# Re-scheduling the adjacency slab builds of the second relational layer across the group loop

A Trainium2 kernel in raw Bass, reviewed for correctness before it was run.

## The reference

~~~python
import numpy as np
import jax
import jax.numpy as jnp
def _softmax(x, axis=-1):
    return jax.nn.softmax(x, axis=axis)
def _gelu(x):
    return jax.nn.gelu(x, approximate=True)
def _silu(x):
    return jax.nn.silu(x)
def _sigmoid(x):
    return jax.nn.sigmoid(x)
def _layernorm(x, axis=-1, eps=1e-05):
    m = jnp.mean(x, axis=axis, keepdims=True)
    v = jnp.var(x, axis=axis, keepdims=True)
    return (x - m) / jnp.sqrt(v + eps)
def _scatter_add(tgt, idx, src, axis=0):
    return tgt.at[idx].add(src)
def _segment_sum(src, seg, n):
    return jax.ops.segment_sum(src, seg, n)
kernel_name = 'mk_gnn_preln_d2_gnn_r32_084715'
def setup_inputs(seed: int=0):
    np.random.seed(seed)
    _w = jnp.asarray
    def _rec_inputs():
        import jax
        import jax.numpy as jnp
        _gk = jax.random.key(seed)
        x = -0.000202 + 1 * jax.random.normal(jax.random.fold_in(_gk, 1), (3125, 128), jnp.float32)
        src = jax.random.randint(jax.random.fold_in(_gk, 2), (100000,), 0, 3125, jnp.int32)
        dst = jax.random.randint(jax.random.fold_in(_gk, 3), (100000,), 0, 3125, jnp.int32)
        _o = jnp.argsort(dst, stable=True)
        src = src[_o]
        dst = dst[_o]
        edge_type_200 = jax.random.randint(jax.random.fold_in(_gk, 13), (100000,), 0, 200, jnp.int32)
        edge_weight1 = jax.random.uniform(jax.random.fold_in(_gk, 14), (100000, 1), jnp.float32, 0.0, 0.999998)
        return (x, src, dst, edge_type_200, edge_weight1)
    x, src, dst, edge_type_200, edge_weight1 = _rec_inputs()
    def _L0_gnn_setup():
        import jax, jax.numpy as jnp
        import numpy as np
        N, E, H, O, R, B = (50000, 18750, 128, 128, 200, 8)
        def _rel_layer(h, src, dst, etype, norm, V, comp, loop_w, bias, activation):
            c = comp[etype]
            num_bases, out_dim = (V.shape[0], V.shape[2])
            m = jnp.zeros((src.shape[0], out_dim), h.dtype)
            for b in range(num_bases):
                xb = h @ V[b]
                m = m + c[:, b, None] * xb[src]
            m = m * norm
            agg = jax.ops.segment_sum(m, dst, num_segments=h.shape[0])
            out = agg + bias + h @ loop_w
            return jax.nn.relu(out) if activation else out
        key = jax.random.key(seed)
        ks = jax.random.split(key, 13)
        s = 1.0 / np.sqrt(H).astype(np.float32)
        sb = 1.0 / np.sqrt(B).astype(np.float32)
        return {'feats': jax.random.normal(ks[0], (N, H), jnp.float32), 'src': jax.random.randint(ks[1], (E,), 0, N, jnp.int32), 'dst': jax.random.randint(ks[2], (E,), 0, N, jnp.int32), 'etype': jax.random.randint(ks[3], (E,), 0, R, jnp.int32), 'norm': jax.random.uniform(ks[4], (E, 1), jnp.float32), 'V1': jax.random.normal(ks[5], (B, H, H), jnp.float32) * s, 'comp1': jax.random.normal(ks[6], (R, B), jnp.float32) * sb, 'loop1': jax.random.normal(ks[7], (H, H), jnp.float32) * s, 'bias1': jnp.zeros((H,), jnp.float32), 'V2': jax.random.normal(ks[8], (B, H, O), jnp.float32) * s, 'comp2': jax.random.normal(ks[9], (R, B), jnp.float32) * sb, 'loop2': jax.random.normal(ks[10], (H, O), jnp.float32) * s, 'bias2': jnp.zeros((O,), jnp.float32)}
    _L0_gnn_all = _L0_gnn_setup()
    _L0_gnn_in = {k: v for k, v in _L0_gnn_all.items() if k in ('V1', 'comp1', 'loop1', 'bias1', 'V2', 'comp2', 'loop2', 'bias2')}
    del _L0_gnn_all
    def _L1_gnn_setup():
        import jax, jax.numpy as jnp
        import numpy as np
        N_NODES = 3125
        N_EDGES = 50000
        IN_DIM = 128
        HID_DIM = 128
        def _gcn_norm(edge_index, num_nodes):
            loops = jnp.arange(num_nodes, dtype=edge_index.dtype)
            src = jnp.concatenate([edge_index[0], loops])
            dst = jnp.concatenate([edge_index[1], loops])
            deg = jax.ops.segment_sum(jnp.ones_like(dst, dtype=jnp.float32), dst, num_segments=num_nodes)
            dinv = jnp.where(deg > 0, jax.lax.rsqrt(deg), 0.0)
            norm = dinv[src] * dinv[dst]
            return (src, dst, norm)
        def _gcn_conv(x, W, b, src, dst, norm, num_nodes):
            h = x @ W
            msg = h[src] * norm[:, None]
            out = jax.ops.segment_sum(msg, dst, num_segments=num_nodes)
            return out + b
        key = jax.random.key(seed)
        k_x, k_e, k_w1, k_w2 = jax.random.split(key, 4)
        x = jax.random.normal(k_x, (N_NODES, IN_DIM), dtype=jnp.float32)
        edge_index = jax.random.randint(k_e, (2, N_EDGES), 0, N_NODES, dtype=jnp.int64)
        s1 = 1.0 / np.sqrt(IN_DIM)
        s2 = 1.0 / np.sqrt(HID_DIM)
        W1 = jax.random.uniform(k_w1, (IN_DIM, HID_DIM), jnp.float32, -s1, s1)
        b1 = jnp.zeros((HID_DIM,), jnp.float32)
        W2 = jax.random.uniform(k_w2, (HID_DIM, HID_DIM), jnp.float32, -s2, s2)
        b2 = jnp.zeros((HID_DIM,), jnp.float32)
        return {'x': x, 'edge_index': edge_index, 'W1': W1, 'b1': b1, 'W2': W2, 'b2': b2}
    _L1_gnn_all = _L1_gnn_setup()
    _L1_gnn_in = {k: v for k, v in _L1_gnn_all.items() if k in ('W1', 'b1', 'W2', 'b2')}
    del _L1_gnn_all
    return {'x': x, 'src': src, 'dst': dst, 'edge_type_200': edge_type_200, 'edge_weight1': edge_weight1, 'L0_gnn_V1': _L0_gnn_in['V1'], 'L0_gnn_comp1': _L0_gnn_in['comp1'], 'L0_gnn_loop1': _L0_gnn_in['loop1'], 'L0_gnn_bias1': _L0_gnn_in['bias1'], 'L0_gnn_V2': _L0_gnn_in['V2'], 'L0_gnn_comp2': _L0_gnn_in['comp2'], 'L0_gnn_loop2': _L0_gnn_in['loop2'], 'L0_gnn_bias2': _L0_gnn_in['bias2'], 'L1_gnn_W1': _L1_gnn_in['W1'], 'L1_gnn_b1': _L1_gnn_in['b1'], 'L1_gnn_W2': _L1_gnn_in['W2'], 'L1_gnn_b2': _L1_gnn_in['b2']}
def reference(x, src, dst, edge_type_200, edge_weight1, L0_gnn_V1, L0_gnn_comp1, L0_gnn_loop1, L0_gnn_bias1, L0_gnn_V2, L0_gnn_comp2, L0_gnn_loop2, L0_gnn_bias2, L1_gnn_W1, L1_gnn_b1, L1_gnn_W2, L1_gnn_b2):
    import jax
    import jax.numpy as jnp
    def _L0_gnn_ref(feats, src, dst, etype, norm, V1, comp1, loop1, bias1, V2, comp2, loop2, bias2):
        import jax, jax.numpy as jnp
        import numpy as np
        N, E, H, O, R, B = (50000, 18750, 128, 128, 200, 8)
        def _rel_layer(h, src, dst, etype, norm, V, comp, loop_w, bias, activation):
            c = comp[etype]
            num_bases, out_dim = (V.shape[0], V.shape[2])
            m = jnp.zeros((src.shape[0], out_dim), h.dtype)
            for b in range(num_bases):
                xb = h @ V[b]
                m = m + c[:, b, None] * xb[src]
            m = m * norm
            agg = jax.ops.segment_sum(m, dst, num_segments=h.shape[0])
            out = agg + bias + h @ loop_w
            return jax.nn.relu(out) if activation else out
        h = _rel_layer(feats, src, dst, etype, norm, V1, comp1, loop1, bias1, True)
        h = _rel_layer(h, src, dst, etype, norm, V2, comp2, loop2, bias2, False)
        return h
    def _L1_gnn_ref(x, edge_index, W1, b1, W2, b2):
        import jax, jax.numpy as jnp
        import numpy as np
        N_NODES = 3125
        N_EDGES = 50000
        IN_DIM = 128
        HID_DIM = 128
        def _gcn_norm(edge_index, num_nodes):
            loops = jnp.arange(num_nodes, dtype=edge_index.dtype)
            src = jnp.concatenate([edge_index[0], loops])
            dst = jnp.concatenate([edge_index[1], loops])
            deg = jax.ops.segment_sum(jnp.ones_like(dst, dtype=jnp.float32), dst, num_segments=num_nodes)
            dinv = jnp.where(deg > 0, jax.lax.rsqrt(deg), 0.0)
            norm = dinv[src] * dinv[dst]
            return (src, dst, norm)
        def _gcn_conv(x, W, b, src, dst, norm, num_nodes):
            h = x @ W
            msg = h[src] * norm[:, None]
            out = jax.ops.segment_sum(msg, dst, num_segments=num_nodes)
            return out + b
        n = x.shape[0]
        src, dst, norm = _gcn_norm(edge_index, n)
        h = _gcn_conv(x, W1, b1, src, dst, norm, n)
        h = jax.nn.relu(h)
        return _gcn_conv(h, W2, b2, src, dst, norm, n)
    edge_index = jnp.stack([src, dst])
    h = jnp.maximum(_layernorm(x, axis=-1), 0.0)
    x = x + _L0_gnn_ref(h, src, dst, edge_type_200, edge_weight1, L0_gnn_V1, L0_gnn_comp1, L0_gnn_loop1, L0_gnn_bias1, L0_gnn_V2, L0_gnn_comp2, L0_gnn_loop2, L0_gnn_bias2)
    h = jnp.maximum(_layernorm(x, axis=-1), 0.0)
    x = x + _L1_gnn_ref(h, edge_index, L1_gnn_W1, L1_gnn_b1, L1_gnn_W2, L1_gnn_b2)
    return x
_drawn_inputs = setup_inputs
def setup_inputs(seed=0):
    import zlib
    import numpy as np
    out = dict(_drawn_inputs(seed))
    spreads = {'L0_gnn_bias1': (0.0, 0.1),
     'L0_gnn_bias2': (0.0, 0.483),
     'L1_gnn_b1': (0.0, 0.8),
     'L1_gnn_b2': (0.0, 0.439)}
    factors = {'L1_gnn_W1': 5.214, 'L1_gnn_W2': 3.276}
    for name, (base, spread) in spreads.items():
        noise = np.random.default_rng([zlib.crc32(name.encode()), seed]).standard_normal(out[name].shape)
        drawn = base * np.exp(spread * noise) if base else spread * noise
        out[name] = jnp.asarray(drawn.astype(out[name].dtype))
    for name, factor in factors.items():
        out[name] = (out[name] * factor).astype(out[name].dtype)
    return out
~~~

## The kernel before

This version passed the check below.

Parts that the change does not touch are left out, as marked.

~~~python
from contextlib import ExitStack
import concourse.bass as bass
import numpy as np
from concourse import mybir
ALU = mybir.AluOpType
ACT = mybir.ActivationFunctionType
AX = mybir.AxisListType
F32, F16, BF16, I32 = mybir.dt.float32, mybir.dt.float16, mybir.dt.bfloat16, mybir.dt.int32
P = 128
N, D, E, R, NB = 3125, 128, 100000, 200, 8
GROUPS = -(-N // P)
LAST_ROWS = N - (GROUPS - 1) * P
TILES = 784
RAW = 7
WIN = 16
WPG = P // WIN
WINDOWS = GROUPS * WPG
LAST_WINDOWS = -(-LAST_ROWS // WIN)
SPAN = 6
CHUNK = 16
RING = 4 * CHUNK
CHUNKS = TILES // CHUNK
SRC_BLOCKS = GROUPS
AW = SRC_BLOCKS * WIN
ET = 8
ET_CHUNKS = TILES // ET
RH = R // 2
PAD_DST = 4000
EPS = 1e-5
def after(eng, sem, value):
    if isinstance(value, int) and value <= 0:
        return
    eng.wait_ge(sem, value)
def is_group(g, number):
    return isinstance(g, int) and g == number
class Chain:
    def __init__(self, eng, sem, base=0):
# ... lines 38 to 42 left out
def semaphore(nc, t, ctx, name):
    if t.second_branch and t.numbers:
        return ctx.enter_context(nc.semaphore(name, num=t.numbers.pop()))
    made = ctx.enter_context(nc.semaphore(name))
    if t.first_branch:
        t.numbers.append(made.num)
    return made
def flat(ap):
    return ap.rearrange("p a b -> p (a b)")
def one(ap, g):
    if isinstance(g, int):
        return ap[:, g, :]
    return ap[:, bass.ds(g, 1), :].rearrange("p a b -> p (a b)")
def prepare(nc, io, t):
    x, src, dst, norm = io["x"], io["src"], io["dst"], io["edge_weight1"]
    with ExitStack() as ctx:
        sb = lambda n, s, d: ctx.enter_context(nc.sbuf_tensor("pre_" + n, s, d))
        sem = lambda n: ctx.enter_context(nc.semaphore("pre_" + n))
# ... lines 61 to 80 left out
        ps = lambda n: ctx.enter_context(nc.psum_tensor("pre_" + n, [P, 512], F32))
# ... lines 82 to 175 left out
        def _(dve):
# ... lines 177 to 184 left out
            k.link(ins)
            v.tensor_scalar(rstd[:, :], mv[:, :, 1], EPS, None, ALU.add).then_inc(var_ready, 1)
            dve.wait_ge(dst_in, 48)
            v.tensor_copy(dst_f[:, :, :], raw_dst[:, :, :]).then_inc(dstf_ready, 1)
# ... lines 189 to 206 left out
            dve.wait_ge(first_done, 1)
            k.link(v.tensor_scalar(first[:, :], ps_first[:, 0:WINDOWS], float(TILES - SPAN), None, ALU.min))
            k.link(v.tensor_tensor(vb[:, :, :], first[:, :].unsqueeze(1).to_broadcast(wide),
                                   tile_id[:, :].unsqueeze(2).to_broadcast(wide), ALU.subtract))
            k.link(v.tensor_scalar(vc[:, :, :], vb[:, :, :], 0.0, None, ALU.is_gt))
            k.link(v.scalar_tensor_tensor(out=vc[:, :, :], in0=vb[:, :, :], scalar=float(1 - SPAN), in1=vc[:, :, :],
                                          op0=ALU.is_lt, op1=ALU.add))
# ... lines 214 to 242 left out
            k.link(v.tensor_copy(fb[:, :], ia[:, :]))
            k.link(v.tensor_scalar(t.key[:, :], t.dst[:, :], 32.0, None, ALU.mult))
            k.link(v.scalar_tensor_tensor(out=t.key[:, :], in0=fa[:, :], scalar=16.0, in1=t.key[:, :], op0=ALU.mult, op1=ALU.add))
            k.link(v.scalar_tensor_tensor(out=t.key[:, :], in0=fb[:, :], scalar=-31.0, in1=t.key[:, :], op0=ALU.mult, op1=ALU.add))
# ... lines 247 to 252 left out
            dve.wait_ge(bad_done, 1)
            k.link(v.tensor_scalar(t.slow[:, :], ps_bad[0:1, 0:1], 0.0, None, ALU.is_gt))
class Coefficients:
    def __init__(self, nc, io, t, ctx, name):
        self.nc, self.io, self.t = nc, io, t
        sem = lambda n: semaphore(nc, t, ctx, f"{name}_{n}")
        self.etype = ctx.enter_context(nc.sbuf_tensor(f"{name}_types", [RH, 2, ET * P], I32))
        self.onehot = ctx.enter_context(nc.sbuf_tensor(f"{name}_onehot", [RH, 2, 2, ET * P], BF16))
        self.ps = ctx.enter_context(nc.psum_tensor(f"{name}_ps", [P, 512], F32))
        self.etype_in = [sem("types_in0"), sem("types_in1")]
        self.onehot_ready, self.product_done, self.coef_ready = sem("onehot_ready"), sem("product_done"), sem("coef_ready")
    def load(self, eng, m, s):
        after(eng, self.onehot_ready, m - 1)
        count = ET * P if not isinstance(m, int) else min(ET * P, E - m * ET * P)
        rows = self.io["edge_type_200"].rearrange("(a n) -> a n", a=1)
        eng.dma_start(self.etype[:, s, 0:count], rows[:, bass.ds(m * ET * P, count)].to_broadcast([RH, count]))\
           .then_inc(self.etype_in[s], 16)
    def make_onehot(self, eng, m, half_m, s):
        after(eng, self.product_done, m - 1)
        eng.wait_ge(self.etype_in[s], (half_m + 1) * 16)
        for h in range(2):
            ins = self.nc.vector.tensor_scalar(self.onehot[:, s, h, :], self.etype[:, s, :], self.t.type_id[0:RH, h:h + 1],
                                               None, ALU.is_equal)
        ins.then_inc(self.onehot_ready, 1)
    def multiply(self, eng, m, s):
        after(eng, self.coef_ready, m)
        eng.wait_ge(self.onehot_ready, m + 1)
        for e in range(ET):
            for h in range(2):
                for part in range(3):
                    ins = self.nc.tensor.matmul(self.ps[:, e * 2 * NB:(e + 1) * 2 * NB], self.onehot[:, s, h, e * P:(e + 1) * P],
                                                self.t.comp[:, part, h, :], start=(h == 0 and part == 0),
                                                stop=(h == 1 and part == 2))
        ins.then_inc(self.product_done, 1)
    def scale(self, eng, m):
# ... lines 288 to 293 left out
class Finish:
    def __init__(self, nc, t, ctx, name, layer):
        self.nc, self.t, self.layer = nc, t, layer
        sb = lambda n, s, d: ctx.enter_context(nc.sbuf_tensor(f"{name}_{n}", s, d))
        sem = lambda n: semaphore(nc, t, ctx, f"{name}_{n}")
# ... lines 299 to 301 left out
        self.ps_h = ctx.enter_context(nc.psum_tensor(f"{name}_ps_h", [P, 512], F32))
        self.ps_o = ctx.enter_context(nc.psum_tensor(f"{name}_ps_o", [P, 512], F32))
# ... lines 304 to 313 left out
    def hold(self, act, sem, value):
        if isinstance(value, int) and value <= 0:
            return
        act.wait_ge(sem, value)
        act.sem_inc(self.sem_passed, 1)
# ... lines 319 to 328 left out
    def pe_out(self, pe, g):
        t, m = self.t, self.nc.tensor
        after(pe, self.h_new if self.layer == 0 else self.parts_ready, g)
        pe.wait_ge(self.hT_ready, g + 1)
        for b in range(NB):
# ... lines 334 to 353 left out
    def act_hnT(self, act, g):
        self.hold(act, self.w1_done, g)
        self.hold(act, self.hn_turned, g + 1)
        self.nc.scalar.activation(self.hnT[:, :], self.ps_h[:, P:2 * P], ACT.Copy).then_inc(self.hnT_ready, 1)
    def act_parts(self, act, g, rows_dram=None):
        t, s = self.t, self.nc.scalar
        self.hold(act, self.parts_ready, g + 1)
        s.activation(one(t.HP[0], g), self.hp[:, :], ACT.Copy).then_inc(self.parts_kept, 1)
        out = t.S[0][:, bass.ds(g, 1), :, :].rearrange("p a b c -> p (a b) c")
        s.activation(out, self.parts[:, :, :], ACT.Copy).then_inc(self.parts_kept, 1)
        if rows_dram is not None:
            self.hold(act, self.parts_kept, 2 * (g + 1))
            act.dma_start(rows_dram[bass.ds(g * P, P), :], one(t.HP[0], g)).then_inc(self.rows_out, 16)
    def dve_x(self, dve, g):
# ... lines 368 to 375 left out
        self.k.link(v.bn_aggr(self.mv[:, :], self.stats[:, :]))
        v.tensor_scalar(self.roots[:, 0:1], self.mv[:, 1:2], EPS, None, ALU.add)
        v.tensor_scalar(self.roots[:, 1:2], t.deg[:, bass.ds(g, 1)], 1.0, None, ALU.add).then_inc(self.var_ready, 1)
    def dve_norm(self, dve, g):
        t, v, k = self.t, self.nc.vector, self.k
        dve.wait_ge(self.sd_ready, g + 1)
        k.link(v.reciprocal(self.roots[:, :], self.roots[:, :]))
        v.tensor_scalar(t.dinv[:, bass.ds(g, 1)], self.roots[:, 1:2], 1.0, None, ALU.mult)
        k.link(v.tensor_scalar(self.r[:, :], self.xs[:, :], self.mv[:, 0:1], self.roots[:, 0:1], ALU.subtract, ALU.mult))
        v.tensor_scalar(self.hn[:, :], self.r[:, :], 0.0, None, ALU.max).then_inc(self.hn_ready, 1)
    def dve_parts(self, dve, g):
        t, v, k = self.t, self.nc.vector, self.k
        after(dve, self.parts_kept, 2 * g)
        dve.wait_ge(self.w1_done, g + 1)
        k.link(v.tensor_scalar(self.hp[:, :], self.ps_o[:, P:2 * P], self.roots[:, 1:2], None, ALU.mult))
        split(v, k, self.hp, self.r, self.parts, self.parts_ready)
        assert k.count == 8
def split(v, k, whole, r, parts, done):
    k.link(v.tensor_scalar(parts[:, 0, :], whole[:, :], 1.0, None, ALU.mult))
    k.link(v.tensor_tensor(r[:, :], whole[:, :], parts[:, 0, :], ALU.subtract))
    k.link(v.tensor_scalar(parts[:, 1, :], r[:, :], 1.0, None, ALU.mult))
    v.tensor_tensor(parts[:, 2, :], r[:, :], parts[:, 1, :], ALU.subtract).then_inc(done, 1)
def relational_layer(nc, io, t, layer, rows_in, rows_out):
    name = f"rel{layer}"
    with ExitStack() as ctx:
        sb = lambda n, s, d: ctx.enter_context(nc.sbuf_tensor(f"{name}_{n}", s, d))
        sem = lambda n: semaphore(nc, t, ctx, f"{name}_{n}")
        ps = lambda n: ctx.enter_context(nc.psum_tensor(f"{name}_{n}", [P, 512], F32))
        idx = [sb(f"idx{i}", [P, CHUNK], I32) for i in range(2)]
        match = [sb(f"match{i}", [P, SPAN, WIN], F32) for i in range(2)]
        C = [sb(f"C{i}", [P, SPAN, NB, WIN], F32) for i in range(2)]
        Z = [sb(f"Z{i}", [P, P], F32) for i in range(2)]
        fin = Finish(nc, t, ctx, name, layer)
        ps_z = [ps("ps_z0"), ps("ps_z1")]
        ps_t = ps("ps_t")
        idx_ready = sem("idx_ready")
        ring_even, ring_odd = sem("ring_even"), sem("ring_odd")
        z_done, t_done = sem("z_done"), sem("t_done")
        match_ready, c_ready, z_ready, zt_ready = sem("match_ready"), sem("c_ready"), sem("z_ready"), sem("zt_ready")
        passed = sem("waits_passed")
        ring = t.ring
        M = [sb(f"M{i}", [P, SPAN, AW], BF16) for i in range(2)]
        lo = [sb(f"lo{i}", [P, SPAN, P], BF16) for i in range(2)]
        A = sb("A", [P, SRC_BLOCKS, P], F16)
        ps_a = [ps("ps_a0"), ps("ps_a1")]
        m_ready, a_done, a_kept = sem("m_ready"), sem("a_done"), sem("a_kept")
        deg_done, deg_kept, a_out = sem("deg_done"), sem("deg_kept"), sem("a_out")
        co = Coefficients(nc, io, t, ctx, name) if layer == 0 else None
        block = ctx.enter_context(nc.Block())
        AHEAD = 12
        def hold(eng, s, value):
            if isinstance(value, int) and value <= 0:
                return
            eng.wait_ge(s, value)
            eng.sem_inc(passed, 1)
        def groups(eng, body):
            for parity in range(2):
                body(0, parity)
            with eng.Fori(1, 10) as pair:
                for parity in range(2):
                    body(pair, parity)
            for g in range(20, GROUPS):
                body(g // 2, g % 2)
        def slab(pair, parity):
            g = pair * 2 + parity
            if layer == 0:
                return (g, pair) if parity == 0 and not is_group(g, GROUPS - 1) else None
            if is_group(g, GROUPS - 3):
                return GROUPS - 1, pair
            return (g, pair + 1 if is_group(g, GROUPS - 2) else pair) if parity == 1 else None
        def slabs_before(pair, parity):
            if layer == 0:
                return pair + parity
            return pair + 1 if isinstance(pair, int) and pair * 2 + parity > GROUPS - 3 else pair
        def windows(g):
            return LAST_WINDOWS if is_group(g, GROUPS - 1) else WPG
        def chunks_next(pair, parity):
            if layer or parity == 0:
                return 0
            if isinstance(pair, int):
                return min(8, max(0, ET_CHUNKS - AHEAD - 8 * pair))
            return 8
        @block.gpsimd
        def _(pool):
            g_ = nc.gpsimd
            def chunk(c, half_c, s):
                if not isinstance(c, int) or c >= 4:
                    hold(pool, z_done, (c - 2) * 4)
                landed = (ring_even, ring_odd)[s % 2]
                hold(pool, landed, CHUNK * 16 * half_c)
                g_.tensor_copy(idx[s % 2][:, :], t.idx[:, bass.ds(c * CHUNK, CHUNK)]).then_inc(idx_ready, 1)
                hold(pool, idx_ready, c + 1)
                for i in range(CHUNK):
                    g_.indirect_dma_start(ring[:, s * CHUNK + i, :], None, rows_in,
                                          bass.IndirectOffsetOnAxis(ap=idx[s % 2][:, i:i + 1], axis=0)).then_inc(landed, 16)
            for s in range(4):
                chunk(s, s // 2, s)
            with pool.Fori(1, CHUNKS // 4) as m:
                for s in range(4):
                    chunk(m * 4 + s, m * 2 + s // 2, s)
            chunk(CHUNKS - 1, (CHUNKS - 1) // 2, 0)
        if layer == 0:
            @block.sync
            def _(sp):
                for m in range(AHEAD):
                    co.load(sp, m, m % 2)
                def group(pair, parity):
                    for i in range(chunks_next(pair, parity)):
                        co.load(sp, pair * 8 + (AHEAD + i), i % 2)
                groups(sp, group)
        @block.vector
        def _(dve):
            v = nc.vector
            if layer == 0:
                for m in range(AHEAD):
                    co.make_onehot(dve, m, m // 2, m % 2)
                    if m:
                        co.scale(dve, m - 1)
                co.scale(dve, AHEAD - 1)
            regs = [dve.alloc_register(f"{name}_first{i}") for i in range(WPG)]
            more_regs = [dve.alloc_register(f"{name}_slab_first{i}") for i in range(WPG)] if layer == 1 else None
            def build_factors(j, bj, i, start):
                s = i % 2
                after(dve, a_done, bj - 1)
                for k in range(SPAN):
                    tile = bass.ds(start + k, 1)
                    v.tensor_scalar(M[s][:, k, :], t.iota400[:, :], t.win512[:, bass.ds(j, 1)], t.key[:, tile],
                                    ALU.add, ALU.is_equal)
                    ins = v.tensor_scalar(lo[s][:, k, :], t.iota128[:, :], t.src_lo[:, tile], None, ALU.is_equal)
                ins.then_inc(m_ready, 1)
            def match_nodes(j, i, start):
                s = i % 2
                tiles = bass.ds(start, SPAN)
                shape = [P, SPAN, WIN]
                v.scalar_tensor_tensor(out=match[s][:, :, :], in0=t.dst[:, tiles].unsqueeze(2).to_broadcast(shape),
                                       scalar=t.neg_win[:, bass.ds(j, 1)],
                                       in1=t.iota16[:, :].unsqueeze(1).to_broadcast(shape),
                                       op0=ALU.add, op1=ALU.is_equal).then_inc(match_ready, 1)
            def weigh(j, i, start):
                s, tiles = i % 2, bass.ds(start, SPAN)
                after(dve, z_done, j - 1)
                dve.wait_ge(match_ready, j + 1)
                shape = [P, SPAN, NB, WIN]
                v.tensor_tensor(C[s][:, :, :, :], match[s][:, :, :].unsqueeze(2).to_broadcast(shape),
                                t.coef[layer][:, tiles, :].unsqueeze(3).to_broadcast(shape), ALU.mult).then_inc(c_ready, 1)
            def keep_deg(g, order):
                dve.wait_ge(deg_done, order + 1)
                v.tensor_scalar(t.deg[:, bass.ds(g, 1)], fin.ps_h[:, 2 * P:2 * P + 1], 1.0, None, ALU.mult).then_inc(deg_kept, 1)
            def finish(g, pair, parity, i):
                built = slab(pair, parity)
                if i == layer and built:
                    keep_deg(*built)
                if layer == 0:
                    return
                if i == 1:
                    fin.dve_x(dve, g)
                elif i == 3:
                    fin.dve_norm(dve, g)
                elif i == 7:
                    fin.dve_parts(dve, g)
            def group(pair, parity):
                g = pair * 2 + parity
                dve.load(regs, t.first[0:1, bass.ds(g * WPG, WPG)])
                starts = [dve.snap(r, min_val=0, max_val=TILES - SPAN) for r in regs]
                built, built_starts = slab(pair, parity), starts
                if layer == 1 and is_group(g, GROUPS - 3):
                    dve.load(more_regs, t.first[0:1, bass.ds(built[0] * WPG, WPG)])
                    built_starts = [dve.snap(r, min_val=0, max_val=TILES - SPAN) for r in more_regs]
                chunks = chunks_next(pair, parity)
                if layer == 0:
                    made = AHEAD + pair * 8
                    dve.wait_ge(co.coef_ready, min(made, ET_CHUNKS) if isinstance(made, int) else made)
                for i in range(WPG):
                    m = pair * 8 + (AHEAD + i)
                    if i < chunks:
                        co.make_onehot(dve, m, pair * 4 + (AHEAD + i) // 2, i % 2)
                    if i < windows(g):
                        match_nodes(g * WPG + i, i, starts[i])
                    if built:
                        build_factors(built[0] * WPG + i, built[1] * WPG + i, i, built_starts[i])
                    if i < windows(g):
                        weigh(g * WPG + i, i, starts[i])
                    if 0 < i <= chunks:
                        co.scale(dve, m - 1)
                    if not (isinstance(g, int) and g == 0):
                        finish(g - 1, pair - (1 - parity), 1 - parity, i)
                if chunks == WPG:
                    co.scale(dve, pair * 8 + (AHEAD + WPG - 1))
            groups(dve, group)
            for i in range(WPG):
                finish(GROUPS - 1, GROUPS // 2, 0, i)
        @block.tensor
        def _(pe):
            m_ = nc.tensor
            if layer == 0:
                for m in range(AHEAD):
                    co.multiply(pe, m, m % 2)
            regs = [pe.alloc_register(f"{name}_pos{i}") for i in range(SPAN)]
            def turn(g, i):
                j = g * WPG + i
                pe.wait_ge(z_ready, j + 1)
                after(pe, zt_ready, j)
                m_.transpose(ps_t[:, 0:P], Z[i % 2][:, :], t.ident[:, :]).then_inc(t_done, 1)
            def group(pair, parity):
                g = pair * 2 + parity
                is_last, is_first, built = is_group(g, GROUPS - 1), is_group(g, 0), slab(pair, parity)
                after(pe, deg_kept, slabs_before(pair, parity))
                fin.pe_turn(pe, g)
                for i in range(WPG):
                    if i < windows(g):
                        j, s = g * WPG + i, i % 2
                        pe.load(regs, t.pos[0:1, bass.ds(j, 1), 0:SPAN].rearrange("p a b -> p (a b)"))
                        at = [pe.snap(r, min_val=0, max_val=RING - 1) for r in regs]
                        if i == 0:
                            pe.wait_ge(ring_even, (g + 1) * (16 * CHUNK))
                            pe.wait_ge(ring_odd, (g if is_last else g + 1) * (16 * CHUNK))
                        if i == WPG // 2 and not is_last:
                            pe.wait_ge(ring_even, (g + 2) * (16 * CHUNK))
                        after(pe, z_ready, j - 1)
                        pe.wait_ge(c_ready, j + 1)
                        for k in range(SPAN):
                            ins = m_.matmul(ps_z[s][:, 0:P], C[s][:, k, :, :].rearrange("p b w -> p (b w)"), one(ring, at[k]),
                                            start=(k == 0), stop=(k == SPAN - 1))
                        ins.then_inc(z_done, 1)
                    if built:
                        bj, s = built[1] * WPG + i, i % 2
                        after(pe, a_kept, bj - 1)
                        pe.wait_ge(m_ready, bj + 1)
                        for k in range(SPAN):
                            ins = m_.matmul(ps_a[s][:, 0:AW], lo[s][:, k, :], M[s][:, k, :], start=(k == 0), stop=(k == SPAN - 1))
                        ins.then_inc(a_done, 1)
                    if i < chunks_next(pair, parity):
                        co.multiply(pe, pair * 8 + (AHEAD + i), i % 2)
                    if 0 < i <= windows(g):
                        turn(g, i - 1)
                    if layer == 1 and not is_first:
                        if i == 4:
                            pe.wait_ge(fin.hT_ready, g + 1)
# ... lines 614 to 619 left out
                fin.pe_out(pe, g)
                if built:
                    pe.wait_ge(a_kept, (built[1] + 1) * WPG)
                    for b in range(SRC_BLOCKS):
                        ins = m_.matmul(fin.ps_h[:, 2 * P:2 * P + 1], A[:, b, :], t.ones16[:, 0:1],
# ... lines 625 to 631 left out
        def _(act):
# ... lines 633 to 640 left out
            def finish(g, i):
                if layer == 0 and i == 0:
                    fin.act_relu(act, g, rows_out)
                if layer == 1 and i == 1:
                    fin.act_x(act, g)
                if layer == 1 and i == 5:
                    fin.act_hnT(act, g)
                if layer == 1 and i == 7:
                    fin.act_parts(act, g)
            def group(pair, parity):
                g = pair * 2 + parity
                built = slab(pair, parity)
                fin.act_stage(act, g)
                for i in range(WPG):
                    j, s = g * WPG + i, i % 2
                    if i < windows(g):
                        hold(act, z_done, j + 1)
                        hold(act, t_done, j - 1)
                        s_.activation(Z[s][:, :], ps_z[s][:, 0:P], ACT.Copy).then_inc(z_ready, 1)
                    if built:
                        if i == 0:
                            hold(act, deg_done, built[1])
                            hold(act, a_out, built[1] * 16)
                        bj = built[1] * WPG + i
                        hold(act, a_done, bj + 1)
                        s_.activation(A[:, :, i * WIN:(i + 1) * WIN],
                                      ps_a[s][:, 0:AW].rearrange("p (b w) -> p b w", w=WIN), ACT.Copy).then_inc(a_kept, 1)
                    if 0 < i <= windows(g):
                        keep_zt(g, i - 1)
                    if not (isinstance(g, int) and g == 0):
                        finish(g - 1, i)
                if windows(g) == WPG:
                    keep_zt(g, WPG - 1)
                if built:
                    hold(act, a_kept, (built[1] + 1) * WPG)
                    act.dma_start(t.A_dram[bass.ds(built[0], 1), :, :].rearrange("a p n -> (a p) n"),
                                  A[:, :, :].rearrange("p b n -> p (b n)")).then_inc(a_out, 16)
            groups(act, group)
# ... lines 679 to 683 left out
SLOTS = 5
def dense_layer(nc, t, layer, out):
    name = f"gcn{layer}"
    last = layer == 1
    with ExitStack() as ctx:
        sb = lambda n, s, d: ctx.enter_context(nc.sbuf_tensor(f"{name}_{n}", s, d))
        sem = lambda n: semaphore(nc, t, ctx, f"{name}_{n}")
        ps = lambda n: ctx.enter_context(nc.psum_tensor(f"{name}_{n}", [P, 512], F32))
        A = [sb(f"A{s}", [P, SRC_BLOCKS, P], F16) for s in range(SLOTS)]
# ... lines 693 to 717 left out
        def _(pe):
            def group(g, s, m):
# ... lines 720 to 724 left out
                ins.then_inc(agg_done, 1)
                if not last:
                    tail.pe_turn(pe, g - 1, z[(s - 1) % SLOTS])
                    tail.pe_multiply(pe, g - 2)
            slots(pe, group)
            if not last:
                tail.pe_turn(pe, GROUPS - 1, z[(GROUPS - 1) % SLOTS])
                tail.pe_multiply(pe, GROUPS - 2)
                tail.pe_multiply(pe, GROUPS - 1)
        @block.scalar
        def _(act):
            def group(g, s, m):
                if last:
                    tail.store(act, g, z[s], out, z_out[s])
                else:
                    tail.act(act, g)
            slots(act, group)
# ... lines 742 to 745 left out
        def _(dve):
            v = nc.vector
            def group(g, s, m):
                dve.wait_ge(agg_done, g + 1)
                if last:
                    after(dve, z_out[s], m * 16)
                k = Chain(dve, chain, 3 * g if last else 2 * g)
                k.link(v.tensor_reduce(z[s][:, :], ps_g[s][:, 0:3 * P].rearrange("p (c n) -> p n c", c=3), AX.X, ALU.add))
                tail.combine(dve, v, k, g, z[s])
                if not last:
                    tail.dve_split(dve, g - 2)
            slots(dve, group)
            if not last:
                tail.dve_split(dve, GROUPS - 2)
                tail.dve_split(dve, GROUPS - 1)
class DenseTail:
    def __init__(self, nc, t, ctx, name, last):
        self.nc, self.t, self.last = nc, t, last
        sem = lambda n: semaphore(nc, t, ctx, f"{name}_{n}")
        self.z_ready, self.passed = sem("z_ready"), sem("waits_passed")
        self.layer = 1 if last else 0
        if not last:
            sb = lambda n, s, d: ctx.enter_context(nc.sbuf_tensor(f"{name}_{n}", s, d))
            ps = lambda n: ctx.enter_context(nc.psum_tensor(f"{name}_{n}", [P, 512], F32))
# ... lines 770 to 774 left out
    def combine(self, dve, v, k, g, z):
# ... lines 776 to 779 left out
        if self.last:
            k.link(ins)
            v.tensor_tensor(z[:, :], z[:, :], one(t.X, g), ALU.add).then_inc(self.z_ready, 1)
        else:
            ins.then_inc(self.z_ready, 1)
    def pe_turn(self, pe, g, z):
        if isinstance(g, int) and g < 0:
            return
        after(pe, self.zT_ready, g)
        pe.wait_ge(self.z_ready, g + 1)
        self.nc.tensor.transpose(self.ps_t[:, 0:P], z[:, :], self.t.ident[:, :]).then_inc(self.turned, 1)
    def hold(self, act, sem, value):
        if isinstance(value, int) and value <= 0:
            return
        act.wait_ge(sem, value)
        act.sem_inc(self.passed, 1)
    def store(self, act, g, z, out, done):
        rows = LAST_ROWS if isinstance(g, int) and g == GROUPS - 1 else P
        self.hold(act, self.z_ready, g + 1)
        act.dma_start(out[bass.ds(g * P, rows), :], z[0:rows, :]).then_inc(done, 16)
# ... lines 800 to 809 left out
    def pe_multiply(self, pe, g):
        if isinstance(g, int) and g < 0:
            return
        pe.wait_ge(self.zT_ready, g + 1)
        after(pe, self.parts_ready, g)
        self.nc.tensor.matmul(self.ps_o[:, 0:P], self.zT[:, :], self.t.W[3][:, :], start=True, stop=True).then_inc(self.w_done, 1)
    def dve_split(self, dve, g):
        if isinstance(g, int) and g < 0:
            return
        v = self.nc.vector
        after(dve, self.parts_kept, 2 * g)
        dve.wait_ge(self.w_done, g + 1)
        k = Chain(dve, self.chain, 4 * g)
        k.link(v.tensor_scalar(self.hp[:, :], self.ps_o[:, 0:P], self.t.dinv[:, bass.ds(g, 1)], None, ALU.mult))
        split(v, k, self.hp, self.r, self.parts, self.parts_ready)
def any_order_coefficients(nc, io, t):
# ... lines 826 to 848 left out
class AnyOrder:
    def __init__(self, nc, t, ctx, name, rows_in):
        self.nc, self.t, self.rows_in, self.name = nc, t, rows_in, name
        sb = lambda n, s, d: ctx.enter_context(nc.sbuf_tensor(f"{name}_{n}", s, d))
        sem = lambda n: semaphore(nc, t, ctx, f"{name}_{n}")
# ... lines 854 to 858 left out
    def gather(self, pool):
        with pool.Fori(0, GROUPS) as g:
            with pool.Fori(0, TILES) as tile:
# ... lines 862 to 866 left out
                pool.sem_inc(self.passed, 1)
                self.nc.gpsimd.indirect_dma_start(self.rows[:, :], None, self.rows_in,
                                                  bass.IndirectOffsetOnAxis(ap=self.idx[:, 0:1], axis=0)).then_inc(self.landed, 16)
            pool.wait_ge(self.done, (g + 1) * TILES + 1)
# ... lines 871 to 880 left out
def any_order_relational(nc, t, layer, rows_in, rows_out):
    name = f"any_rel{layer}"
    with ExitStack() as ctx:
        ps = lambda n: ctx.enter_context(nc.psum_tensor(f"{name}_{n}", [P, 512], F32))
        C = ctx.enter_context(nc.sbuf_tensor(f"{name}_C", [P, NB, P], F32))
# ... lines 886 to 890 left out
        HB = NB // 2
# ... lines 892 to 917 left out
        def _(act):
            with act.Fori(0, GROUPS) as g:
# ... lines 920 to 922 left out
                if layer == 0:
                    fin.act_relu(act, g, rows_out)
                else:
                    fin.act_x(act, g)
                    fin.act_hnT(act, g)
# ... lines 928 to 930 left out
        def _(dve):
# ... lines 932 to 935 left out
            with dve.Fori(0, GROUPS) as g:
                v.memset(fin.ZT[:, :, :], 0.0).then_inc(way.cleared, 1)
                dve.wait_ge(way.cleared, g + (2 if layer == 0 else 1))
                dve.sem_inc(way.dve_passed, 1)
                with dve.Fori(0, TILES) as tile:
# ... lines 941 to 954 left out
                if layer == 1:
                    fin.dve_x(dve, g)
                    fin.dve_norm(dve, g)
                    fin.dve_parts(dve, g)
                else:
                    dve.wait_ge(fin.out_done, g + 1)
def any_order_gcn(nc, t, layer, rows_in, rows_out, out):
    name = f"any_gcn{layer}"
    last = layer == 1
    with ExitStack() as ctx:
        z = ctx.enter_context(nc.sbuf_tensor(f"{name}_z", [P, P], F32))
        ps_g = ctx.enter_context(nc.psum_tensor(f"{name}_ps_g", [P, 512], F32))
        tail = DenseTail(nc, t, ctx, name, last)
        way = AnyOrder(nc, t, ctx, name, rows_in)
        chain, stored = semaphore(nc, t, ctx, f"{name}_chain"), semaphore(nc, t, ctx, f"{name}_stored")
# ... lines 970 to 978 left out
        def _(pe):
            pe.sem_inc(way.done, 1)
            def group(g):
                with pe.Fori(0, TILES) as tile:
# ... lines 983 to 985 left out
                    nc.tensor.matmul(ps_g[:, 0:P], way.match[:, :], way.rows[:, :], start=True, stop=True).then_inc(way.done, 1)
                if not last:
                    pe.wait_ge(tail.z_ready, g + 1)
                    nc.tensor.transpose(tail.ps_t[:, 0:P], z[:, :], t.ident[:, :]).then_inc(tail.turned, 1)
# ... lines 990 to 993 left out
        def _(act):
            def group(g):
                if last:
                    tail.store(act, g, z, out, stored)
                else:
                    tail.hold(act, tail.turned, g + 1)
                    nc.scalar.activation(tail.zT[:, :], tail.ps_t[:, 0:P], ACT.Relu).then_inc(tail.zT_ready, 1)
# ... lines 1001 to 1007 left out
        def _(dve):
            v = nc.vector
            def group(g):
# ... lines 1011 to 1013 left out
                with dve.Fori(0, TILES) as tile:
# ... lines 1015 to 1018 left out
                    dve.wait_ge(way.sum_ready, n + 1)
                tail.combine(dve, v, Chain(dve, chain, (2 if last else 1) * g), g, z)
                if last:
                    dve.wait_ge(stored, (g + 1) * 16)
                else:
                    dve.wait_ge(tail.w_done, g + 1)
                    v.tensor_scalar(tail.hp[:, :], tail.ps_o[:, 0:P], t.dinv[:, bass.ds(g, 1)], None, ALU.mult)\
                     .then_inc(tail.parts_ready, 1)
                    dve.wait_ge(tail.parts_kept, g + 1)
# ... lines 1028 to 1030 left out
def program(nc, io, out, force_slow=False):
    t = Tensors()
    t.numbers, t.first_branch, t.second_branch = [], False, False
    with ExitStack() as ctx:
        sb = lambda n, s, d: ctx.enter_context(nc.sbuf_tensor(n, s, d))
        dram = lambda n, s, d: nc.dram_tensor(n, s, d, kind="Internal").ap()
# ... lines 1037 to 1057 left out
        right = lambda c, n, s, d: c.enter_context(nc.sbuf_tensor(n, s, d, side="right"))
        left = lambda c, n, s, d: c.enter_context(nc.sbuf_tensor(n, s, d))
        t.HP, t.S = [None, None], [None, None]
        t.first_branch = True
        with nc.If(slow == 0):
            with ExitStack() as parts:
                with ExitStack() as edges:
# ... lines 1065 to 1068 left out
                    t.S[0] = right(parts, "hp0_parts", [P, GROUPS, 3, D], BF16)
                    relational_layer(nc, io, t, 1, t.h2_dram, None)
                t.HP[1] = right(parts, "hp1", [P, GROUPS, D], F32)
                t.S[1] = right(parts, "hp1_parts", [P, GROUPS, 3, D], BF16)
# ... lines 1073 to 1075 left out
        with nc.Else():
            with ExitStack() as parts:
                t.coef = [left(parts, f"any_coef{i}", [P, TILES, NB], F32) for i in range(2)]
                t.HP = [left(parts, f"any_hp{i}", [P, GROUPS, D], F32) for i in range(2)]
                t.S = [left(parts, "any_parts", [P, GROUPS, 3, D], BF16), None]
                any_order_coefficients(nc, io, t)
                any_order_relational(nc, t, 0, t.h1_dram, t.h2_dram)
                any_order_relational(nc, t, 1, t.h2_dram, hp_rows[0])
                any_order_gcn(nc, t, 0, hp_rows[0], hp_rows[1], out)
                any_order_gcn(nc, t, 1, hp_rows[1], None, out)
_INS = ["x", "src", "dst", "edge_type_200", "edge_weight1", "L0_gnn_V1", "L0_gnn_comp1", "L0_gnn_loop1", "L0_gnn_bias1",
        "L0_gnn_V2", "L0_gnn_comp2", "L0_gnn_loop2", "L0_gnn_bias2", "L1_gnn_W1", "L1_gnn_b1", "L1_gnn_W2", "L1_gnn_b2"]
def kernel(**inputs):
# ... lines 1089 to 1094 left out
    for name in _INS:
        a = _np.ascontiguousarray(inputs[name])
        arrays[f"in_{name}_dram"] = a
        io[name] = nc.dram_tensor(f"in_{name}_dram", a.shape, _mybir.dt.from_np(a.dtype), kind="ExternalInput").ap()
    out = nc.dram_tensor("out_0_dram", (N, D), _mybir.dt.float32, kind="ExternalOutput").ap()
    program(nc, io, out)
    r = _run(nc, [arrays], core_ids=[0])
    return r.results[0]["out_0_dram"]
~~~

## The change

The second relational layer builds 13 of the 25 adjacency slabs: the odd ones and slab 24. The change moves each odd slab one group earlier, so even group g builds slab g + 1, and slab 24 is built in group 1 instead of near the end. Slab orders and the count of slabs finished before each group are renumbered to match. The vector engine now loads a second set of window starts whenever layer 1 builds a slab, since the slab is never the current group.

~~~diff
--- before.py
+++ after.py
@@ -437,17 +437,17 @@
             for g in range(20, GROUPS):
                 body(g // 2, g % 2)
         def slab(pair, parity):
             g = pair * 2 + parity
+            if is_group(g, GROUPS - 1):
+                return None
             if layer == 0:
-                return (g, pair) if parity == 0 and not is_group(g, GROUPS - 1) else None
-            if is_group(g, GROUPS - 3):
-                return GROUPS - 1, pair
-            return (g, pair + 1 if is_group(g, GROUPS - 2) else pair) if parity == 1 else None
+                return (g, pair) if parity == 0 else None
+            if is_group(g, 1):
+                return GROUPS - 1, 1
+            return (g + 1, pair if is_group(g, 0) else pair + 1) if parity == 0 else None
         def slabs_before(pair, parity):
-            if layer == 0:
-                return pair + parity
-            return pair + 1 if isinstance(pair, int) and pair * 2 + parity > GROUPS - 3 else pair
+            return pair + parity if layer == 0 or is_group(pair, 0) else pair + (parity + 1)
         def windows(g):
             return LAST_WINDOWS if is_group(g, GROUPS - 1) else WPG
         def chunks_next(pair, parity):
             if layer or parity == 0:
@@ -537,9 +537,9 @@
                 g = pair * 2 + parity
                 dve.load(regs, t.first[0:1, bass.ds(g * WPG, WPG)])
                 starts = [dve.snap(r, min_val=0, max_val=TILES - SPAN) for r in regs]
                 built, built_starts = slab(pair, parity), starts
-                if layer == 1 and is_group(g, GROUPS - 3):
+                if layer == 1 and built:
                     dve.load(more_regs, t.first[0:1, bass.ds(built[0] * WPG, WPG)])
                     built_starts = [dve.snap(r, min_val=0, max_val=TILES - SPAN) for r in more_regs]
                 chunks = chunks_next(pair, parity)
                 if layer == 0:
~~~

## The check

The check is the build for the chip, then a run in the instruction-level simulator with its race detector on. The run must end, and the outputs must be finite and agree with the reference within bounds. The ways it can end:

A. it passes
B. a data race: two accesses to the same memory (SBUF, PSUM or DRAM) that nothing orders, a PSUM bank conflict among them
C. a semaphore race: a wait that different increments can meet, or an increment or clear that is not ordered with a wait and can change what the wait sees
D. deadlock or hang: instructions wait on each other for ever, whether the build finds the cycle, the simulator stops, or the run times out
E. NaN or inf turns up in an output or on the way
F. wrong values: finite, but they differ from the reference by more than the check allows
G. a read of memory that was never written or still holds another tile's data, or an access out of bounds
H. the build refuses the kernel: no space, an operand or instruction that the hardware rules do not allow, or a check of the builder such as low-precision accumulation
I. the chip stops the program with an error

## The review, before the run

GROUPS is 25 (3125 rows, 53 in the last group). `groups` emits pair 0 statically. It then runs `eng.Fori(1, 10)` with a symbolic `pair` for groups 2 to 19, and emits groups 20 to 24 statically.

**Slab table, layer 1, as intended.** Group 0 builds slab 1 with order 0. Group 1 builds slab 24 with order 1. Group 2 builds slab 3 with order 2, and so on to group 22, which builds slab 23 with order 12. That is 13 distinct slabs with dense orders. Layer 0 is unchanged: even slabs 0 to 22, orders 0 to 11.

**`slabs_before`.** Groups 0, 1, 2, 3, 4 and 24 give 0, 1, 2, 3, 3 and 13. These equal the number of slabs built earlier, provided each one is also acknowledged on `deg_kept`.

**Who increments `deg_kept`.** Only `keep_deg` does. The vector engine calls it one group late, through `finish(g - 1, pair - (1 - parity), 1 - parity, i)`, which recomputes `built = slab(pair, parity)` for the previous group.
- Slab 1: group 1 is static and calls `finish` with (0, 0). `slab` returns (1, 0), so `keep_deg` runs and `deg_kept` becomes 1.
- Slab 24: it was built in group 1, so its `keep_deg` belongs to group 2. Group 2 is the first trip of the `Fori`, where `pair` is a register expression.
- There the call is `slab(pair - 1, 1)`, and `g` is not an int. `is_group` begins with `isinstance(g, int)`, so `is_group(g, 1)` is False. Parity 1 then returns None.
- The loop body therefore has no `keep_deg` for an odd predecessor, and `keep_deg(24, 1)` is never emitted.

**Consequence.** On the tensor engine, group 2 begins with `after(pe, deg_kept, slabs_before(pair, parity))`, which is 1 + 0 + 1 = 2. `deg_kept` is 1.
- The next increment comes from group 3, through `slab(pair, 0)`. It needs `deg_done` >= 3, which the tensor engine reaches only at the end of group 2.
- ScalarE stops in group 2 at `hold(act, z_done, j + 1)` with j = 16, since `z_done` is 16.
- The vector engine cannot get past window 2 of group 2. `weigh` wants `z_done` >= 17 and `build_factors` wants `a_done` >= 17, and both stand at 16. It may stop sooner in `dve_x` at i == 1.
- GpSimd then stops on `z_done` as well. No engine can move.

The old special case was group 22, whose successor 23 is static, so `finish` saw integers. The new special case sits directly before the symbolic loop. Without the wait, `t.deg` column 24 would stay unwritten and be read by `dve_x` for the last group.

**Checked and sound:**
- `A` reuse: `hold(act, a_out, built[1] * 16)` and `hold(act, deg_done, built[1])` use dense orders. Consecutive slabs in groups 0, 1 and 2 resemble the old 22 and 23.
- `M`, `lo` and `ps_a`: waits on `a_done` and `a_kept` use `built[1] * WPG + i`, which runs 0 to 103 without a gap.
- The degree column of `fin.ps_h`: the tensor engine waits on `deg_kept` before the next group's turn, so there is no bank overlap.
- `t.first` bounds: slab 24 reads columns 192 to 199 of 200, as before.
- `built_starts`: loaded for the slab that is built, so `M` uses the right tiles.
- The closing `finish(GROUPS - 1, ...)` calls: `slab` returns None for group 24, as needed.
- Numerics and dtypes are untouched.

A lesser doubt is register pressure: eight more snapped values now live inside the symbolic loop. Group 22 already held both sets, though with an integer `pair`.

Least trust: the pair of `slab` and `finish` at the boundary between group 1 and the loop.

A 3%, B 2%, C 2%, D 86%, E 1%, F 1%, G 2%, H 3%, I 0%.

Forecast: D

## The result

The version deadlocked.

~~~text
DeadlockException: Deadlock detected!
simulate(): machine quiescent with 5 timeline(s) still parked — deadlock:
  core 0 I-12400: parked on SemWait { wait: SyncWait { sync_type: semaphore, id: 172, ant_name: Some("rel1_z_done"), wait_mode: sem_ge_reg, wait_value: None, wait_reg: Some("Pool_tmp_12397") }, receive_overhead_ns: 8 }
  core 0 I-17729: parked on SemWait { wait: SyncWait { sync_type: semaphore, id: 183, ant_name: Some("rel1_deg_kept"), wait_mode: sem_ge_reg, wait_value: None, wait_reg: Some("PE_tmp_17725") }, receive_overhead_ns: 12 }
  core 0 I-21703: parked on SemWait { wait: SyncWait { sync_type: semaphore, id: 153, ant_name: Some("rel1_turned"), wait_mode: sem_ge_reg, wait_value: None, wait_reg: Some("Activation_tmp_21700") }, receive_overhead_ns: 4 }
  core 0 I-22512: parked on SemWait { wait: SyncWait { sync_type: semaphore, id: 97, ant_name: Some("barrier_Pool_Activation_PE_DVE_SP_release"), wait_mode: sem_ge_imm, wait_value: Some(1), wait_reg: None }, receive_overhead_ns: 0 }
  core 0 I-27055: parked on SemWait { wait: SyncWait { sync_type: semaphore, id: 180, ant_name: Some("rel1_a_done"), wait_mode: sem_ge_reg, wait_value: None, wait_reg: Some("DVE_tmp_14047") }, receive_overhead_ns: 11 }
  Core 0: DVE waits for PE, PE waits for DVE.
  The program has branches, so an instruction said to be still to come may never run.
  Core 0: DVE is stuck at I-27055 (FusedRegOps, just before kernel.py:502): rel1_a_done (Sem180) is 16 and must be >= 17. PE I-17821 (Matmult, kernel.py:605) would add 1, but comes 28 instructions after I-17729, where PE is stuck; 23 more instructions would add to it.
  Core 0: PE is stuck at I-17729 (RegisterAlu, just before kernel.py:328): rel1_deg_kept (Sem183) is 1 and must be >= 2. DVE I-14652 (TensorScalarPtr, kernel.py:523) would add 1, but comes 210 instructions after I-27055, where DVE is stuck; 2 more instructions would add to it.
  Core 0: SP is stuck at I-22512 (EventSemaphore, just before kernel.py:714): barrier_Pool_Activation_PE_DVE_SP_release (Sem97) is 0 and must be >= 1. PL I-22515 (EventSemaphore) would add 4, but comes 79 instructions after I-12400, where PL is stuck; 7 more instructions would add to it.
  Core 0: PL is stuck at I-12400 (EventSemaphore, just before kernel.py:466): rel1_z_done (Sem172) is 16 and must be >= 20. PE I-17807 (Matmult, kernel.py:597) would add 1, but comes 20 instructions after I-17729, where PE is stuck; 51 more instructions would add to it.
  ... the rest is left out
~~~

## The repair

A later version passed the same check. Against the failing version:

~~~diff
--- before.py
+++ after.py
@@ -436,23 +436,24 @@
                     body(pair, parity)
             for g in range(20, GROUPS):
                 body(g // 2, g % 2)
         def slab(pair, parity):
             g = pair * 2 + parity
             if is_group(g, GROUPS - 1):
                 return None
             if layer == 0:
                 return (g, pair) if parity == 0 else None
-            if is_group(g, 1):
-                return GROUPS - 1, 1
-            return (g + 1, pair if is_group(g, 0) else pair + 1) if parity == 0 else None
+            if is_group(g, GROUPS - 4):
+                return GROUPS - 1, pair + 1
+            return (g + 1, pair + 1 if is_group(g, GROUPS - 3) else pair) if parity == 0 else None
         def slabs_before(pair, parity):
-            return pair + parity if layer == 0 or is_group(pair, 0) else pair + (parity + 1)
+            more = layer == 1 and isinstance(pair, int) and pair >= (GROUPS - 3) // 2
+            return pair + (parity + 1 if more else parity)
         def windows(g):
             return LAST_WINDOWS if is_group(g, GROUPS - 1) else WPG
         def chunks_next(pair, parity):
             if layer or parity == 0:
                 return 0
             if isinstance(pair, int):
                 return min(8, max(0, ET_CHUNKS - AHEAD - 8 * pair))
             return 8
         @block.gpsimd
~~~

## Why

The layer 1 slab built in group g is acknowledged one group later. In the vector engine's `group`, the call `finish(g - 1, pair - (1 - parity), 1 - parity, i)` runs `built = slab(pair, parity)` again for the previous group. Only `if i == layer and built:` leads to `keep_deg`, the sole place where `deg_kept` is incremented. `slab` must therefore give the same answer at the build and in the next group's `finish`.

The changed lines break that. `if is_group(g, 1):` with `return GROUPS - 1, 1` fires in group 1, which `groups` emits statically, so slab 24 is built there. Its acknowledgement belongs to group 2. That is the first trip of `with eng.Fori(1, 10) as pair:`, where `g` is not an int. `is_group` tests `isinstance(g, int)`, so it is False there, and parity 1 returns None. No `keep_deg` for slab 24 is ever emitted.

The arithmetic fits the message:
- Groups 0 and 1 give 16 windows and two slabs, so `z_done` and `a_done` both stand at 16. Slab 1 was kept in group 1, so `deg_kept` is 1.
- The tensor engine starts group 2 with `after(pe, deg_kept, slabs_before(pair, parity))`. With pair 1 and parity 0 that is 1 + (0 + 1) = 2. The tool says 1, needs 2.
- In group 2 the vector engine builds slab 3 with order 2. At i = 2 `bj` is 18, so `after(dve, a_done, bj - 1)` wants 17. The tool says 16, needs 17.

In code order, the tensor engine's `deg_kept` wait stands before its group 2 matmuls, which feed `a_done`. The vector engine's `a_done` wait stands in group 2, and its next `keep_deg` stands in group 3. So the vector engine waits for the tensor engine, and the tensor engine waits for the vector engine. Running further ahead would not free it: the `keep_deg` in group 3 has order 2 and waits for `deg_done` >= 3, which the tensor engine supplies only at the end of group 2.

GpSimd is held at `z_done` >= 20, which is `(c - 2) * 4` with c = 7. ScalarE is parked on `rel1_turned`, and SP at a barrier.

The tool names one instruction, at kernel.py:523, that would add to `deg_kept`, and "2 more". The code emits exactly those: one in the loop body at parity 1, one in group 21 and one in group 23. With group 1's, that makes 1 + 9 + 2 = 12 increments over the whole run for 13 slabs.

The repair moves slab 24 to `GROUPS - 4`, group 21. Group 22, its successor, is static, so `finish` sees integers and `keep_deg(24, 11)` is emitted. Orders are then 0 to 10 for the even groups 0 to 20, 11 for slab 24, and 12 for slab 23 in group 22. This cures the fault: the increment and the write of `t.deg` column 24 now exist.

The new `slabs_before` follows from the move. It gives 1 at group 2, 11 at group 21, 12 at group 22 and 13 at groups 23 and 24, each equal to the slabs built before. With the failing version's `slabs_before`, group 2 would still ask for 2 after one slab (not run).

Lowering the `deg_kept` waits alone would leave column 24 without its `keep_deg` (not run). The vector engine's `if layer == 1 and built:` load is untouched by the repair and is no cause.

Not settled: which line ScalarE's wait comes from, since the `turned` code of `Finish` is left out.

## On a chip

It would hang on a chip too, since the next `deg_kept` increment stands behind vector engine waits that the tensor engine, itself waiting for that increment, would have to satisfy first. This rests on the code and on the Trainium skill, "Debugging Trainium Hangs", which names an unsatisfiable set of semaphore waits as a cause of kernel hangs; no chip run is shown.

## The review in hindsight

The forecast and the cause were right. The deciding step was to evaluate `slab` a second time, at the point where the next group's `finish` calls it: "There the call is `slab(pair - 1, 1)`, and `g` is not an int." The review then compared `slabs_before` = 2 with `deg_kept` = 1 at the first loop trip, which is the pair of numbers the tool printed. The `a_done` limit of 17 against 16 in window 2 of group 2 and GpSimd's stop on `z_done` were also confirmed.

One detail was wrong. The review says "ScalarE stops in group 2 at `hold(act, z_done, j + 1)` with j = 16", but the tool has it parked on `rel1_turned`. The printed `fin.act_stage(act, g)` stands ahead of the window loop, and its body is left out, so the place of ScalarE's stop could not be stated so firmly. This does not affect the cycle.

## What to carry to other kernels

When a schedule function is called both for the current trip and, one trip later, for the previous one, evaluate it from both call sites, above all where static trips meet a symbolic loop. A special case keyed on an integer index cannot fire inside the loop, so its delayed half is lost if the next trip is symbolic. After renumbering, count the emitted increments over the whole run against the largest wait; here it was 12 against 13.
